# Semaphore counting convention of the per-layer signals: starting value and wait targets

A Trainium2 kernel in raw Bass, reviewed for correctness before it was run.

## The reference

~~~python
import numpy as np
import jax
import jax.numpy as jnp
def _softmax(x, axis=-1):
    return jax.nn.softmax(x, axis=axis)
def _gelu(x):
    return jax.nn.gelu(x, approximate=True)
def _silu(x):
    return jax.nn.silu(x)
def _sigmoid(x):
    return jax.nn.sigmoid(x)
def _layernorm(x, axis=-1, eps=1e-05):
    m = jnp.mean(x, axis=axis, keepdims=True)
    v = jnp.var(x, axis=axis, keepdims=True)
    return (x - m) / jnp.sqrt(v + eps)
def _scatter_add(tgt, idx, src, axis=0):
    return tgt.at[idx].add(src)
def _segment_sum(src, seg, n):
    return jax.ops.segment_sum(src, seg, n)
kernel_name = 'mk_macaron_d1_jaxref_r8_94b707'
def setup_inputs(seed: int=0):
    np.random.seed(seed)
    _w = jnp.asarray
    def _L0_attn_setup():
        import jax, jax.numpy as jnp
        import numpy as np
        EPS = 1e-08
        key = jax.random.key(seed)
        x = jax.random.normal(key, (32, 200, 128), dtype=jnp.float32)
        return {'x': x}
    _L0_attn_in = _L0_attn_setup()
    def _L0_ffn_setup():
        import jax, jax.numpy as jnp
        import numpy as np
        D_MODEL = 128
        N_HEADS = 16
        HEAD_DIM = D_MODEL // N_HEADS
        KV_LATENT = 64
        N_EXPERTS = 4
        D_HIDDEN = 4 * D_MODEL
        B, T = (2, 128)
        def rmsnorm(x, w, eps=1e-06):
            return w * (x * jax.lax.rsqrt(jnp.mean(x * x, axis=-1, keepdims=True) + eps))
        def layernorm(x, g, b, eps=1e-05):
            mu = jnp.mean(x, axis=-1, keepdims=True)
            var = jnp.mean((x - mu) ** 2, axis=-1, keepdims=True)
            return (x - mu) * jax.lax.rsqrt(var + eps) * g + b
        def apply_rope(x):
            t, d = (x.shape[2], x.shape[3])
            half = d // 2
            pos = jnp.arange(t, dtype=x.dtype)[:, None]
            inv_freq = 1.0 / 10000.0 ** (jnp.arange(half, dtype=x.dtype) / half)
            ang = pos * inv_freq[None, :]
            sin, cos = (jnp.sin(ang), jnp.cos(ang))
            x1, x2 = (x[..., :half], x[..., half:])
            return jnp.concatenate([x1 * cos - x2 * sin, x1 * sin + x2 * cos], axis=-1)
        def mla_attention(x, Wq, Wdkv, Wuk, Wuv, Wo, ln_g, ln_b):
            b, t, _ = x.shape
            q = (x @ Wq.T).reshape(b, t, N_HEADS, HEAD_DIM).transpose(0, 2, 1, 3)
            latent = layernorm(x @ Wdkv.T, ln_g, ln_b)
            k = (latent @ Wuk.T).reshape(b, t, N_HEADS, HEAD_DIM).transpose(0, 2, 1, 3)
            v = (latent @ Wuv.T).reshape(b, t, N_HEADS, HEAD_DIM).transpose(0, 2, 1, 3)
            q = apply_rope(q)
            k = apply_rope(k)
            scores = jnp.einsum('bhqd,bhkd->bhqk', q, k) / np.sqrt(HEAD_DIM)
            causal = jnp.tril(jnp.ones((t, t), dtype=bool))
            scores = jnp.where(causal, scores, -jnp.inf)
            attn = jax.nn.softmax(scores, axis=-1)
            out = jnp.einsum('bhqk,bhkd->bhqd', attn, v).transpose(0, 2, 1, 3).reshape(b, t, D_MODEL)
            return out @ Wo.T
        def moe(x, gate_w, gate_b, W1, b1, W2, b2):
            logits = x @ gate_w.T + gate_b
            top = jnp.argmax(logits, axis=-1)
            onehot = jax.nn.one_hot(top, N_EXPERTS, dtype=x.dtype)
            h = jax.nn.relu(jnp.einsum('btd,ehd->bteh', x, W1) + b1)
            y = jnp.einsum('bteh,edh->bted', h, W2) + b2
            return jnp.einsum('bted,bte->btd', y, onehot)
        key = jax.random.key(seed)
        ks = jax.random.split(key, 16)
        s = lambda fan_in: 1.0 / np.sqrt(fan_in)
        return {'x': jax.random.normal(ks[0], (B, T, D_MODEL), jnp.float32), 'norm1_w': jnp.ones((D_MODEL,), jnp.float32), 'norm2_w': jnp.ones((D_MODEL,), jnp.float32), 'Wq': jax.random.normal(ks[1], (D_MODEL, D_MODEL), jnp.float32) * s(D_MODEL), 'Wdkv': jax.random.normal(ks[2], (KV_LATENT, D_MODEL), jnp.float32) * s(D_MODEL), 'Wuk': jax.random.normal(ks[3], (D_MODEL, KV_LATENT), jnp.float32) * s(KV_LATENT), 'Wuv': jax.random.normal(ks[4], (D_MODEL, KV_LATENT), jnp.float32) * s(KV_LATENT), 'Wo': jax.random.normal(ks[5], (D_MODEL, D_MODEL), jnp.float32) * s(D_MODEL), 'ln_g': jnp.ones((KV_LATENT,), jnp.float32), 'ln_b': jnp.zeros((KV_LATENT,), jnp.float32), 'gate_w': jax.random.normal(ks[6], (N_EXPERTS, D_MODEL), jnp.float32) * s(D_MODEL), 'gate_b': jnp.zeros((N_EXPERTS,), jnp.float32), 'W1': jax.random.normal(ks[7], (N_EXPERTS, D_HIDDEN, D_MODEL), jnp.float32) * s(D_MODEL), 'b1': jnp.zeros((N_EXPERTS, D_HIDDEN), jnp.float32), 'W2': jax.random.normal(ks[8], (N_EXPERTS, D_MODEL, D_HIDDEN), jnp.float32) * s(D_HIDDEN), 'b2': jnp.zeros((N_EXPERTS, D_MODEL), jnp.float32)}
    _L0_ffn_in = _L0_ffn_setup()
    _d = {'L0_attn_x': _L0_attn_in['x'], 'L0_ffn_norm1_w': _L0_ffn_in['norm1_w'], 'L0_ffn_norm2_w': _L0_ffn_in['norm2_w'], 'L0_ffn_Wq': _L0_ffn_in['Wq'], 'L0_ffn_Wdkv': _L0_ffn_in['Wdkv'], 'L0_ffn_Wuk': _L0_ffn_in['Wuk'], 'L0_ffn_Wuv': _L0_ffn_in['Wuv'], 'L0_ffn_Wo': _L0_ffn_in['Wo'], 'L0_ffn_ln_g': _L0_ffn_in['ln_g'], 'L0_ffn_ln_b': _L0_ffn_in['ln_b'], 'L0_ffn_gate_w': _L0_ffn_in['gate_w'], 'L0_ffn_gate_b': _L0_ffn_in['gate_b'], 'L0_ffn_W1': _L0_ffn_in['W1'], 'L0_ffn_b1': _L0_ffn_in['b1'], 'L0_ffn_W2': _L0_ffn_in['W2'], 'L0_ffn_b2': _L0_ffn_in['b2']}
    _x0 = _d['L0_attn_x']
    _d['L0_attn_x'] = jax.random.normal(jax.random.fold_in(jax.random.key(seed), 1), (4, 512, 128), dtype=_x0.dtype)
    del _x0
    return _d
def reference(L0_attn_x, L0_ffn_norm1_w, L0_ffn_norm2_w, L0_ffn_Wq, L0_ffn_Wdkv, L0_ffn_Wuk, L0_ffn_Wuv, L0_ffn_Wo, L0_ffn_ln_g, L0_ffn_ln_b, L0_ffn_gate_w, L0_ffn_gate_b, L0_ffn_W1, L0_ffn_b1, L0_ffn_W2, L0_ffn_b2):
    def _L0_attn_ref(x):
        import jax, jax.numpy as jnp
        import numpy as np
        EPS = 1e-08
        norms = jnp.linalg.norm(x, axis=-1)
        dots = jnp.einsum('bil,bjl->bij', x, x)
        sim = dots / jnp.maximum(norms[:, :, None] * norms[:, None, :], EPS)
        atten = jax.nn.softmax(sim, axis=-1)
        out = jnp.einsum('bij,bjl->bil', atten, x) + x
        return out
    def _L0_ffn_ref(x, norm1_w, norm2_w, Wq, Wdkv, Wuk, Wuv, Wo, ln_g, ln_b, gate_w, gate_b, W1, b1, W2, b2):
        import jax, jax.numpy as jnp
        import numpy as np
        D_MODEL = 128
        N_HEADS = 16
        HEAD_DIM = D_MODEL // N_HEADS
        KV_LATENT = 64
        N_EXPERTS = 4
        D_HIDDEN = 4 * D_MODEL
        B, T = (2, 128)
        def rmsnorm(x, w, eps=1e-06):
            return w * (x * jax.lax.rsqrt(jnp.mean(x * x, axis=-1, keepdims=True) + eps))
        def layernorm(x, g, b, eps=1e-05):
            mu = jnp.mean(x, axis=-1, keepdims=True)
            var = jnp.mean((x - mu) ** 2, axis=-1, keepdims=True)
            return (x - mu) * jax.lax.rsqrt(var + eps) * g + b
        def apply_rope(x):
            t, d = (x.shape[2], x.shape[3])
            half = d // 2
            pos = jnp.arange(t, dtype=x.dtype)[:, None]
            inv_freq = 1.0 / 10000.0 ** (jnp.arange(half, dtype=x.dtype) / half)
            ang = pos * inv_freq[None, :]
            sin, cos = (jnp.sin(ang), jnp.cos(ang))
            x1, x2 = (x[..., :half], x[..., half:])
            return jnp.concatenate([x1 * cos - x2 * sin, x1 * sin + x2 * cos], axis=-1)
        def mla_attention(x, Wq, Wdkv, Wuk, Wuv, Wo, ln_g, ln_b):
            b, t, _ = x.shape
            q = (x @ Wq.T).reshape(b, t, N_HEADS, HEAD_DIM).transpose(0, 2, 1, 3)
            latent = layernorm(x @ Wdkv.T, ln_g, ln_b)
            k = (latent @ Wuk.T).reshape(b, t, N_HEADS, HEAD_DIM).transpose(0, 2, 1, 3)
            v = (latent @ Wuv.T).reshape(b, t, N_HEADS, HEAD_DIM).transpose(0, 2, 1, 3)
            q = apply_rope(q)
            k = apply_rope(k)
            scores = jnp.einsum('bhqd,bhkd->bhqk', q, k) / np.sqrt(HEAD_DIM)
            causal = jnp.tril(jnp.ones((t, t), dtype=bool))
            scores = jnp.where(causal, scores, -jnp.inf)
            attn = jax.nn.softmax(scores, axis=-1)
            out = jnp.einsum('bhqk,bhkd->bhqd', attn, v).transpose(0, 2, 1, 3).reshape(b, t, D_MODEL)
            return out @ Wo.T
        def moe(x, gate_w, gate_b, W1, b1, W2, b2):
            logits = x @ gate_w.T + gate_b
            top = jnp.argmax(logits, axis=-1)
            onehot = jax.nn.one_hot(top, N_EXPERTS, dtype=x.dtype)
            h = jax.nn.relu(jnp.einsum('btd,ehd->bteh', x, W1) + b1)
            y = jnp.einsum('bteh,edh->bted', h, W2) + b2
            return jnp.einsum('bted,bte->btd', y, onehot)
        x = x + mla_attention(rmsnorm(x, norm1_w), Wq, Wdkv, Wuk, Wuv, Wo, ln_g, ln_b)
        x = x + moe(rmsnorm(x, norm2_w), gate_w, gate_b, W1, b1, W2, b2)
        return x
    x = L0_attn_x
    x = x + 0.5 * _L0_ffn_ref(_layernorm(x, axis=-1), L0_ffn_norm1_w, L0_ffn_norm2_w, L0_ffn_Wq, L0_ffn_Wdkv, L0_ffn_Wuk, L0_ffn_Wuv, L0_ffn_Wo, L0_ffn_ln_g, L0_ffn_ln_b, L0_ffn_gate_w, L0_ffn_gate_b, L0_ffn_W1, L0_ffn_b1, L0_ffn_W2, L0_ffn_b2)
    x = x + _L0_attn_ref(_layernorm(x, axis=-1))
    x = x + 0.5 * _L0_ffn_ref(_layernorm(x, axis=-1), L0_ffn_norm1_w, L0_ffn_norm2_w, L0_ffn_Wq, L0_ffn_Wdkv, L0_ffn_Wuk, L0_ffn_Wuv, L0_ffn_Wo, L0_ffn_ln_g, L0_ffn_ln_b, L0_ffn_gate_w, L0_ffn_gate_b, L0_ffn_W1, L0_ffn_b1, L0_ffn_W2, L0_ffn_b2)
    return x
_drawn_inputs = setup_inputs
def setup_inputs(seed=0):
    import zlib
    import numpy as np
    out = dict(_drawn_inputs(seed))
    spreads = {'L0_ffn_norm1_w': (1.0, 0.2),
     'L0_ffn_norm2_w': (1.0, 0.2),
     'L0_ffn_ln_g': (1.0, 0.2),
     'L0_ffn_ln_b': (0.0, 0.1),
     'L0_ffn_gate_b': (0.0, 0.1),
     'L0_ffn_b1': (0.0, 0.1),
     'L0_ffn_b2': (0.0, 0.1)}
    factors = {}
    for name, (base, spread) in spreads.items():
        noise = np.random.default_rng([zlib.crc32(name.encode()), seed]).standard_normal(out[name].shape)
        drawn = base * np.exp(spread * noise) if base else spread * noise
        out[name] = jnp.asarray(drawn.astype(out[name].dtype))
    for name, factor in factors.items():
        out[name] = (out[name] * factor).astype(out[name].dtype)
    return out
~~~

## The kernel before

This version passed the check below.

Parts that the change does not touch are left out, as marked.

~~~python
from contextlib import ExitStack
import numpy as np
import concourse.bass as bass
from concourse import mybir
F32 = mybir.dt.float32
BF16 = mybir.dt.bfloat16
ALU = mybir.AluOpType
ACT = mybir.ActivationFunctionType
AX = mybir.AxisListType
P = 128
B, T, D = 4, 512, 128
NT = T // P
NH, HD = 16, 8
NPAIR = NH // 2
NG = NH // 4
LAT = 64
NE, HID = 4, 512
NC = HID // P
NCH = NE * NC
SLOT_Q = (0, 0, 0, 1, 1, 2)
SLOT_K = (0, 1, 2, 0, 1, 0)
MAXROW = 8 * len(SLOT_Q)
PCOLS = 1280
KT_AT = {0: (0, 0), 1: (512, 128), 3: (896, 384), 2: (1024, 256)}
MASKED = -1e30
SCALE = float(1.0 / np.sqrt(HD))
LN_EPS, RMS_EPS, COS_EPS = 1e-5, 1e-6, 1e-8
RECIP_CAP = 1e18
class Signal:
    def __init__(self, sem, ffn, mid=0):
        self.sem, self.ffn, self.mid = sem, ffn, mid
    def at(self, part, n):
        kind, layer, b = part
        if layer == 0:
            return b * self.ffn + n
        base = B * self.ffn + n + (self.mid if kind == "ffn" else 0)
        return b * (self.ffn + self.mid) + base
DVE_FFN, DVE_MID = 18, 9
def program(nc, x_in, out, w):
    ctx = ExitStack()
    with ctx:
        def sb(name, shape, dt=F32):
            return ctx.enter_context(nc.sbuf_tensor(name, shape, dt))
        def sem(name):
            return ctx.enter_context(nc.semaphore(name))
        def signal(name, ffn, mid=0):
            return Signal(sem(name), ffn, mid)
        between = nc.dram_tensor("between", [B, T, D], F32, kind="Internal").ap()
        q_parts_d = nc.dram_tensor("q_parts_d", [3, P, T], BF16, kind="Internal").ap()
        k_parts_d = nc.dram_tensor("k_parts_d", [3, P, T], BF16, kind="Internal").ap()
        nmax_d = nc.dram_tensor("nmax_d", [3 * NH, T], BF16, kind="Internal").ap()
        wq = sb("wq", [P, 2, P])
        wdkv = sb("wdkv", [P, LAT])
        wukv_raw = sb("wukv_raw", [LAT, 2 * P])
        lat_affine = sb("lat_affine", [LAT, P])
        wk = sb("wk", [P, 2, P])
        wv = sb("wv", [P, P])
        wo = sb("wo", [P, P])
        gate = sb("gate", [P, NE])
        gate_b = sb("gate_b", [P, NE])
        w1 = sb("w1", [P, NE * HID])
        w2 = sb("w2", [P, NCH, D])
        b1 = sb("b1", [P, NCH])
        b2 = sb("b2", [NE, D])
        relu_b1 = sb("relu_b1", [P, NCH])
        relu_b1_by_e = sb("relu_b1_by_e", [P, NCH, NE])
        idle_sum = sb("idle_sum", [P, 1])
        own_bias = sb("own_bias", [NE, D])
        n1w = sb("n1w", [P, 1])
        n2w = sb("n2w", [P, 1])
        lng = sb("lng", [LAT, 1])
        lnb = sb("lnb", [LAT, 1])
        cos = sb("cos", [P, T])
        sin = sb("sin", [P, T])
        ident = sb("ident", [P, P])
        ident_b = sb("ident_b", [P, P], BF16)
        mask_q = sb("mask_q", [P, P], BF16)
        mask_k = sb("mask_k", [P, P], BF16)
        sel_e = sb("sel_e", [NE, NE, P], BF16)
        rank = sb("rank", [P, NT, NE])
        half_pow = sb("half_pow", [P, 8])
        x = sb("x", [P, NT, D])
        u = sb("u", [P, NT, D + 1])
        n = sb("n", [P, NT, D])
        stats = sb("stats", [P, NT, 6])
        mv = sb("mv", [P, NT, 2])
        met = sb("met", [P, 1])
        zero = sb("zero", [P, 1])
        powin = sb("powin", [P, 8])
        powout = sb("powout", [P, 8])
        nT = sb("nT", [P, T])
        zn = sb("zn", [P, NT, P])
        znT = sb("znT", [P, T])
        rope_a = sb("rope_a", [P, 2, T])
        rope_b = sb("rope_b", [P, 2, T])
        qk = sb("qk", [P, 2, T])
        rest = sb("rest", [P, 2, T])
        parts = sb("parts", [P, 2, 3, T], BF16)
        qs = sb("qs", [P, NPAIR, T], BF16)
        kz = sb("kz", [P, NH, T], BF16)
        v = sb("v", [P, NT, NH, 32])
        nmax = sb("nmax", [P, NT, NH])
        nmax_rest = sb("nmax_rest", [P, NT, NH])
        nmax_parts = sb("nmax_parts", [P, NT, P], BF16)
        nmaxT = sb("nmaxT", [3 * NH, T], BF16)
        pT = sb("pT", [P, 2, 4, PCOLS])
        oT_raw = sb("oT_raw", [P, NG, T])
        recip = sb("recip", [P, NT, 4])
        o = sb("o", [P, NT, D])
        oT = sb("oT", [P, T])
        x2 = sb("x2", [P, NT, D])
        square = sb("square", [P, D])
        n2 = sb("n2", [P, NT, D])
        n2T = sb("n2T", [P, T])
        base = sb("base", [P, NT, D])
        logit = sb("logit", [P, NT, NE])
        top = sb("top", [P, NT])
        onehot = sb("onehot", [P, NT, NE])
        ohT = sb("ohT", [NE, T])
        ohT_b = sb("ohT_b", [NE, T], BF16)
        xe = sb("xe", [P, NE, T])
        hid = sb("hid", [P, 4, T])
        yT = sb("yT", [P, T])
        res = sb("res", [P, NT, D])
        rnorm = sb("rnorm", [P, NT])
        rnorm_w = sb("rnorm_w", [P, NT, P])
        rrow = sb("rrow", [P, T])
        sim = xe
        esim = hid
        SC = [ctx.enter_context(nc.psum_tensor(f"score{i}", [P, 2, 512], F32)) for i in range(2)]
        W = [ctx.enter_context(nc.psum_tensor(f"work{i}", [P, 512], F32)) for i in range(2)]
        A = [ctx.enter_context(nc.psum_tensor(f"accum{i}", [P, 512], F32)) for i in range(2)]
        loads = sem("loads")
        ones_loaded = sem("ones_loaded")
        setup_pe = sem("setup_pe")
        setup_dve = sem("setup_dve")
        setup_pool = sem("setup_pool")
        x_loaded = signal("x_loaded", 16, 0)
        pow_in = signal("pow_in", 3, 2)
        pow_out = signal("pow_out", 3, 2)
        dve_step = signal("dve_step", 0)
        pool_step = signal("pool_step", 6)
        n_ready = signal("n_ready", 1)
        u_ready = signal("u_ready", 1, 1)
        qk_ready = signal("qk_ready", 2)
        parts_ready = signal("parts_ready", 2)
        parts_stored = signal("parts_stored", 32)
        stacks_loaded = signal("stacks_loaded", 16 * 26)
        nmax_ready = signal("nmax_ready", 1)
        nmax_stored = signal("nmax_stored", 16)
        nmax_loaded = signal("nmax_loaded", 32)
        sc_full = [signal(f"sc_full{i}", 28) for i in range(2)]
        sc_free = [signal(f"sc_free{i}", 28) for i in range(2)]
        w_full = [signal(f"w_full{i}", 19, 3) for i in range(2)]
        w_free = [signal(f"w_free{i}", 19, 3) for i in range(2)]
        a_full = [signal(f"a_full{i}", 3 - i, 1) for i in range(2)]
        a_free = [signal(f"a_free{i}", 2, 1) for i in range(2)]
        n2_ready = signal("n2_ready", 1)
        onehot_ready = signal("onehot_ready", 1)
        y_step = signal("y_step", NCH)
        yT_ready = signal("yT_ready", 1)
        res_ready = signal("res_ready", 1)
        out_stored = signal("out_stored", 16)
        rnorm_ready = signal("rnorm_ready", 0, 1)
        mid_loaded = sem("mid_loaded")
        setup_steps = sem("setup_steps")
        exp_ready = signal("exp_ready", 0, 4)
        x_new = signal("x_new", 0, 1)
        dve_step.ffn, dve_step.mid = DVE_FFN, DVE_MID
        block = ctx.enter_context(nc.Block())
        (T_N, LATENT, Q, QR, T_Z, K, KR, V, T_NMAX) = range(9)
        T_OUT = 9
        T_O, WO, T_N2, LOGIT, T_OH = range(13, 18)
        MASK = 18
        HIDDEN = 22
        N_STEP = HIDDEN + NCH
        (T_U, RROW, DOTS) = range(3)
        def full(eng, part, k):
            eng.wait_ge(w_full[k % 2].sem, w_full[k % 2].at(part, k // 2 + 1))
        def free(eng, part, k):
            eng.wait_ge(w_free[k % 2].sem, w_free[k % 2].at(part, k // 2 + 1))
        @block.sync
        def _(sp):
            for dst, src in ((wq[:, 0, :], w["WqT"]), (wdkv[:, :], w["WdkvT"]), (wukv_raw[:, 0:P], w["WukT"]),
                             (wukv_raw[:, P:], w["WuvT"]), (wo[:, :], w["WoT"]), (gate[:, :], w["gateT"]),
                             (gate_b[:, :], w["gate_b"].to_broadcast([P, NE])), (b1[:, :], w["b1T"]),
                             (b2[:, :], w["b2"]), (n1w[:, :], w["n1"]), (n2w[:, :], w["n2"]), (lng[:, :], w["ln_g"]),
                             (lnb[:, :], w["ln_b"]), (cos[:, :], w["cos"]), (sin[:, :], w["sin"]),
                             (w1[:, :], w["W1T"]), (w2[:, :, :], w["W2T"])):
                sp.dma_start(dst, src).then_inc(loads, 16)
            sp.wait_ge(setup_pool, 1)
            for j in range(2):
                rows = kz[:, :, :].rearrange("r (p j) n -> r j p n", j=2)[64 * j + MAXROW:64 * j + MAXROW + 3, j]
                sp.dma_start(rows, w["ones"]).then_inc(ones_loaded, 16)
            def ffn(part):
                _, layer, b = part
                if layer == 0:
                    sp.wait_ge(res_ready.sem, res_ready.at(part, 0))
                    sp.dma_start(x[:, :, :], x_in[b].rearrange("(t p) d -> p t d", p=P)).then_inc(x_loaded.sem, 16)
                for s, (dst, q) in enumerate(((q_parts_d, 0), (k_parts_d, 1))):
                    sp.wait_ge(parts_ready.sem, parts_ready.at(part, s + 1))
                    sp.dma_start(dst.rearrange("s p n -> p s n"), parts[:, q]).then_inc(parts_stored.sem, 16)
                for i in range(2):
                    sp.wait_ge(sc_full[i].sem, sc_full[i].at(part, 0))
                sp.wait_ge(parts_stored.sem, parts_stored.at(part, 32))
                for j in range(2):
                    r = 64 * j
                    qd = q_parts_d.rearrange("s (p j d) n -> s j d p n", j=2, d=HD)
                    kd = k_parts_d.rearrange("s (p j d) n -> s j d p n", j=2, d=HD)
                    kzj = kz[:, :, :].rearrange("r (p j) n -> r j p n", j=2)
                    for s in range(6):
                        sp.dma_start(qs[r + 8 * s:r + 8 * s + 8, :, :], qd[SLOT_Q[s], j]).then_inc(stacks_loaded.sem, 16)
                    sp.dma_start(qs[r + MAXROW:r + MAXROW + 3, :, :], w["zeros"]).then_inc(stacks_loaded.sem, 16)
                for j in range(2):
                    r = 64 * j
                    for s in range(6):
                        sp.dma_start(kzj[r + 8 * s:r + 8 * s + 8, j], kd[SLOT_K[s], j]).then_inc(stacks_loaded.sem, 16)
                free(sp, part, T_NMAX)
                sp.dma_start(nmax_d, nmaxT[:, :]).then_inc(nmax_stored.sem, 16)
                sp.wait_ge(nmax_stored.sem, nmax_stored.at(part, 16))
                for j in range(2):
                    r = 64 * j + MAXROW
                    sp.dma_start(qs[r:r + 3, :, :], nmax_d.rearrange("(s p j) n -> j s p n", s=3, j=2)[j])\
                      .then_inc(nmax_loaded.sem, 16)
                sp.wait_ge(res_ready.sem, res_ready.at(part, 1))
                dst = between if layer == 0 else out
                sp.dma_start(dst[b].rearrange("(t p) d -> p t d", p=P), res[:, :, :]).then_inc(out_stored.sem, 16)
            with sp.Fori(0, B) as b:
                ffn(("ffn", 0, b))
            sp.wait_ge(out_stored.sem, 16 * B)
            with sp.Fori(0, B) as b:
                part = ("mid", 1, b)
                sp.wait_ge(res_ready.sem, res_ready.at(part, 0))
                sp.dma_start(x[:, :, :], between[b].rearrange("(t p) d -> p t d", p=P)).then_inc(mid_loaded, 16)
                ffn(("ffn", 1, b))
            sp.wait_ge(out_stored.sem, 2 * 16 * B)
        @block.gpsimd
        def _(pool):
            pool.memset(half_pow[:, :], -0.5)
            pool.memset(zero[:, :], 0.0)
            pool.memset(nmax_parts[:, :, :], 0.0)
            pool.memset(ident[:, :], 0.0)
            pool.memset(ident_b[:, :], 0.0)
            pool.memset(mask_q[:, :], 0.0)
            pool.memset(mask_k[:, :], 0.0)
            pool.memset(sel_e[:, :, :], 0.0)
            pool.memset(lat_affine[:, :], 0.0)
            pool.memset(zn[:, :, :], 0.0)
            pool.memset(kz[:, :, :], 0.0)
            pool.memset(qs[:, :, :], 0.0)
            pool.memset(v[:, :, :, :], 0.0)
            for e in range(NE):
                pool.memset(rank[:, :, e:e + 1], float(NE - e))
            pool.memset(relu_b1_by_e[:, :, :], 0.0)
            pool.memset(u[:, :, D:D + 1], 1.0).then_inc(setup_pool, 1)
            pool.wait_ge(setup_pool, 1)
            pool.memset(zn[:, :, LAT:LAT + 1], 1.0)
            pool.memset(v[:, :, :, HD:HD + 1], 1.0)
            for m in (ident, ident_b):
                pool.affine_select(out=m[:, :], in_=m[:, :], compare_op=ALU.not_equal, fill=1.0, base=0,
                                   pattern=[[-1, P]], channel_multiplier=1)
            pool.affine_select(out=mask_q[:, :], in_=mask_q[:, :], compare_op=ALU.is_ge, fill=MASKED, base=0,
                               pattern=[[-1, P]], channel_multiplier=1)
            pool.affine_select(out=mask_k[:, :], in_=mask_k[:, :], compare_op=ALU.is_ge, fill=MASKED, base=0,
                               pattern=[[1, P]], channel_multiplier=-1)
            last = pool.affine_select(out=sel_e[:, :, :], in_=sel_e[:, :, :], compare_op=ALU.not_equal, fill=1.0, base=0,
                               pattern=[[-1, NE], [0, P]], channel_multiplier=1)
            last.then_inc(setup_pool, 1)
            def power(part, k, cols):
                pool.wait_ge(pow_in.sem, pow_in.at(part, k + 1))
                pool.tensor_tensor(powout[:, 0:cols], powin[:, 0:cols], half_pow[:, 0:cols], ALU.pow)\
                    .then_inc(pow_out.sem, 1)
            def split(part, s):
                zeros = zero[:, 0:1].to_broadcast([P, T])
                pool.wait_ge(parts_stored.sem, parts_stored.at(part, 0))
                pool.wait_ge(qk_ready.sem, qk_ready.at(part, s + 1))
                pool.tensor_tensor(parts[:, s, 0, :], qk[:, s, :], zeros, ALU.add).then_inc(pool_step.sem, 1)
                pool.wait_ge(pool_step.sem, pool_step.at(part, 3 * s + 1))
                pool.tensor_tensor(rest[:, s, :], qk[:, s, :], parts[:, s, 0, :], ALU.subtract).then_inc(pool_step.sem, 1)
                pool.wait_ge(pool_step.sem, pool_step.at(part, 3 * s + 2))
                pool.tensor_tensor(parts[:, s, 1, :], rest[:, s, :], zeros, ALU.add).then_inc(pool_step.sem, 1)
                pool.wait_ge(pool_step.sem, pool_step.at(part, 3 * s + 3))
                pool.tensor_tensor(parts[:, s, 2, :], rest[:, s, :], parts[:, s, 1, :], ALU.subtract)\
                    .then_inc(parts_ready.sem, 1)
            def ffn(part):
                power(part, 0, 8)
                power(part, 1, 4)
                split(part, 0)
                split(part, 1)
                power(part, 2, 4)
            with pool.Fori(0, B) as b:
                ffn(("ffn", 0, b))
            with pool.Fori(0, B) as b:
                mid = ("mid", 1, b)
                power(mid, 0, 4)
                power(mid, 1, 4)
                ffn(("ffn", 1, b))
        @block.scalar
        def _(act):
            def copy_work(part, k, dst, src):
                full(act, part, k)
                nc.scalar.activation(dst, src, ACT.Copy).then_inc(w_free[k % 2].sem, 1)
            def ffn(part):
                copy_work(part, T_N, nT[:, :], W[T_N % 2][:, :])
                copy_work(part, T_Z, znT[:, :], W[T_Z % 2][:, :])
                full(act, part, V)
                nc.scalar.activation(v[:, :, :, 0:HD],
                                     W[V % 2][:, :].rearrange("p (t h d) -> p t h d", t=NT, d=HD), ACT.Copy)\
                    .then_inc(w_free[V % 2].sem, 1)
                full(act, part, T_NMAX)
                nc.scalar.activation(nmaxT[:, :], W[T_NMAX % 2][0:3 * NH, :].bitcast(BF16)[:, 0:T], ACT.Copy)\
                    .then_inc(w_free[T_NMAX % 2].sem, 1)
                for p in range(NPAIR):
                    g, half = p // 2, 2 * (p % 2)
                    if p % 2 == 0:
                        act.wait_ge(a_full[g % 2].sem, a_full[g % 2].at(part, g // 2))
                    for z in range(3):
                        unit = 3 * p + z
                        sc = unit % 2
                        act.wait_ge(sc_full[sc].sem, sc_full[sc].at(part, 16 + unit // 2 + 1))
                        if z < 2:
                            ins = nc.scalar.activation(pT[:, g % 2, half + z, 0:1024],
                                                       SC[sc][:, :, :].rearrange("p a n -> p (a n)"), ACT.Exp, scale=SCALE)
                        else:
                            ins = nc.scalar.activation(pT[:, g % 2, half:half + 2, 1024:PCOLS],
                                                       SC[sc][:, 0, :].rearrange("p (j n) -> p j n", j=2),
                                                       ACT.Exp, scale=SCALE)
                        ins.then_inc(sc_free[sc].sem, 1)
                copy_work(part, T_O, oT[:, :], W[T_O % 2][:, :])
                copy_work(part, T_N2, n2T[:, :], W[T_N2 % 2][:, :])
                full(act, part, T_OH)
                nc.scalar.activation(ohT[:, :], W[T_OH % 2][0:NE, :], ACT.Copy)
                nc.scalar.activation(ohT_b[:, :], W[T_OH % 2][0:NE, :], ACT.Copy).then_inc(w_free[T_OH % 2].sem, 1)
                for c in range(0, NCH, 2):
                    full(act, part, HIDDEN + c)
                    if c >= 4:
                        act.wait_ge(y_step.sem, y_step.at(part, c - 3))
                    nc.scalar.activation(hid[:, c % 4, :], W[(HIDDEN + c) % 2][:, :], ACT.Relu, bias=b1[:, c:c + 1])\
                        .then_inc(w_free[(HIDDEN + c) % 2].sem, 1)
            act.wait_ge(loads, 16 * 17)
            with act.Fori(0, B) as b:
                ffn(("ffn", 0, b))
            with act.Fori(0, B) as b:
                mid = ("mid", 1, b)
                copy_work(mid, T_U, nT[:, :], W[T_U % 2][:, :])
                copy_work(mid, RROW, rrow[:, :], W[RROW % 2][:, :])
                for t in range(NT):
                    free(act, mid, DOTS + t)
                    nc.scalar.activation(esim[:, t, :], sim[:, t, :], ACT.Exp).then_inc(exp_ready.sem, 1)
                ffn(("ffn", 1, b))
        @block.tensor
        def _(pe):
            pe.wait_ge(setup_dve, 1)
            pe.matmul(W[0][:, 0:2 * P], lat_affine[:, :], wukv_raw[:, :], start=True, stop=True).then_inc(setup_pe, 1)
            for c in range(NCH):
                pe.matmul(W[1][:, 0:1], w2[:, c, :], relu_b1[:, c:c + 1], start=(c == 0), stop=(c == NCH - 1))
            for c in range(NCH):
                last = pe.matmul(A[0][0:NE, 0:D], relu_b1_by_e[:, c, :], w2[:, c, :],
                                 start=(c == 0), stop=(c == NCH - 1))
            last.then_inc(setup_pe, 1)
            pe.wait_ge(setup_dve, 2)
            def step(part, k, emit):
                f = w_free[k % 2]
                pe.wait_ge(f.sem, f.at(part, k // 2))
                emit(W[k % 2]).then_inc(w_full[k % 2].sem, 1)
            def transposes(src):
                def emit(bank):
                    for t in range(NT):
                        last = pe.transpose(bank[:, t * P:(t + 1) * P], src(t), ident[:, :])
                    return last
                return emit
            def product(lhsT, rhs, cols):
                return lambda bank: pe.matmul(bank[:, 0:cols], lhsT, rhs, start=True, stop=True)
            def by_token(src, weight, cols):
                def emit(bank):
                    for t in range(NT):
                        last = pe.matmul(bank[:, t * cols:(t + 1) * cols], src[:, t * P:(t + 1) * P], weight,
                                         start=True, stop=True)
                    return last
                return emit
            def max_unit(part, unit):
                p, qt = unit // NT, unit % NT
                sc, cols = unit % 2, (qt + 1) * P
                pe.wait_ge(sc_free[sc].sem, sc_free[sc].at(part, unit // 2))
# ... lines 385 to 389 left out
            def key_tile(bank, at, p, h, kt):
                q0 = kt * P
                pe.matmul(bank[:, at:at + T - q0], kz[:, h, q0:q0 + P], qs[:, p, q0:T], start=True, stop=False)
                return pe.matmul(bank[:, at:at + P], ident_b[:, :], mask_k[:, :], start=False, stop=True)
            def score_unit(part, unit):
                p, z = unit // 3, unit % 3
                sc = unit % 2
                pe.wait_ge(sc_free[sc].sem, sc_free[sc].at(part, 16 + unit // 2))
                if z < 2:
# ... lines 399 to 401 left out
                    last = key_tile(SC[sc][:, 1], 384, p, h, 3)
                else:
                    key_tile(SC[sc][:, 0], 0, p, 2 * p, 2)
                    last = key_tile(SC[sc][:, 0], 256, p, 2 * p + 1, 2)
# ... lines 406 to 420 left out
            def turn_out(part, g):
                pe.wait_ge(a_free[g % 2].sem, a_free[g % 2].at(part, g // 2 + 1))
                step(part, T_OUT + g, transposes(lambda t: oT_raw[:, g, t * P:(t + 1) * P]))
            def ffn(part):
                pe.wait_ge(n_ready.sem, n_ready.at(part, 1))
                step(part, T_N, transposes(lambda t: n[:, t, :]))
# ... lines 427 to 435 left out
                step(part, V, by_token(znT, wv[:, :], P))
                pe.wait_ge(stacks_loaded.sem, stacks_loaded.at(part, stacks_loaded.ffn))
                for unit in range(NPAIR * NT):
                    max_unit(part, unit)
                pe.wait_ge(nmax_ready.sem, nmax_ready.at(part, 1))
                def turn_max(bank):
                    for t in range(NT):
                        last = pe.transpose(bank[:, :].bitcast(BF16)[:, t * P:(t + 1) * P], nmax_parts[:, t, :],
                                            ident_b[:, :])
                    return last
                step(part, T_NMAX, turn_max)
                free(pe, part, V)
# ... lines 448 to 466 left out
                def turn_onehot(bank):
                    for t in range(NT):
                        last = pe.transpose(bank[0:NE, t * P:(t + 1) * P], onehot[:, t, :], ident[:, :])
                    return last
                step(part, T_OH, turn_onehot)
                free(pe, part, T_OH)
# ... lines 473 to 490 left out
                last.then_inc(a_full[0].sem, 1)
            def mid(part):
                pe.wait_ge(u_ready.sem, u_ready.at(part, 1))
                step(part, T_U, transposes(lambda t: u[:, t, 0:D]))
                pe.wait_ge(rnorm_ready.sem, rnorm_ready.at(part, 1))
                def norm_rows(bank):
                    for t in range(NT):
                        last = pe.matmul(bank[:, t * P:(t + 1) * P], rnorm_w[:, t, :], ident[:, :], start=True, stop=True)
                    return last
                step(part, RROW, norm_rows)
                free(pe, part, T_U)
# ... lines 502 to 513 left out
            with pe.Fori(0, B) as b:
                ffn(("ffn", 0, b))
            with pe.Fori(0, B) as b:
                mid(("mid", 1, b))
                ffn(("ffn", 1, b))
        @block.vector
        def _(dve):
            V_ = nc.vector
# ... lines 522 to 568 left out
            def layer_norm(part, k):
                moments(lambda t: x[:, t, :], D)
                if part[0] == "ffn":
                    V_.tensor_scalar(powin[:, 4:8], mv[:, :, 1], 1.0 + RMS_EPS, RMS_EPS * LN_EPS, ALU.mult, ALU.add)
                V_.tensor_scalar(powin[:, 0:4], mv[:, :, 1], LN_EPS, None, ALU.add).then_inc(pow_in.sem, 1)
                dve.wait_ge(pow_out.sem, pow_out.at(part, k + 1))
                if part[0] == "ffn":
                    for t in range(NT):
                        ins = V_.tensor_scalar(n[:, t, :], x[:, t, :], mv[:, t, 0:1], powout[:, 4 + t:5 + t],
# ... lines 578 to 584 left out
            def rope(part, s, k):
# ... lines 586 to 592 left out
                V_.tensor_tensor(qk[:, s, :], rope_a[:, s, :], rope_b[:, s, :], ALU.add).then_inc(qk_ready.sem, 1)
            def ffn(part):
                if part[1] == 0:
                    begin(part)
                    dve.wait_ge(x_loaded.sem, x_loaded.at(part, 16))
                else:
                    begin(part)
                    dve.wait_ge(x_new.sem, x_new.at(part, 0))
# ... lines 601 to 644 left out
                for t in range(NT):
                    ins = V_.tensor_tensor_reduce(square[:, :], x2[:, t, :], x2[:, t, :], 1.0 / D, RMS_EPS,
                                                  ALU.mult, ALU.add, powin[:, t:t + 1])
                    if t == NT - 1:
                        ins.then_inc(pow_in.sem, 1)
                    else:
                        then(ins)
                V_.scalar_tensor_tensor(out=base[:, :, :], in0=x2[:, :, :], scalar=0.5, in1=x[:, :, :],
                                        op0=ALU.mult, op1=ALU.add)
                dve.wait_ge(pow_out.sem, pow_out.at(part, 3))
# ... lines 655 to 662 left out
                for last in (False, True):
# ... lines 664 to 666 left out
                    if last:
                        ins.then_inc(onehot_ready.sem, 1)
                    else:
                        then(ins)
                        then(V_.tensor_tensor(logit[:, :, :], onehot[:, :, :], rank[:, :, :], ALU.mult))
# ... lines 672 to 686 left out
                V_.scalar_tensor_tensor(out=res[:, :, :], in0=A[0][:, :].rearrange("p (t d) -> p t d", t=NT), scalar=0.5,
                                        in1=base[:, :, :], op0=ALU.mult, op1=ALU.add).then_inc(res_ready.sem, 1)
                assert Chain.n == DVE_FFN, Chain.n
            def mid(part):
                b = part[2]
                begin(part)
                dve.wait_ge(mid_loaded, b * 16 + 16)
                layer_norm(part, 0)
                for t in range(NT):
                    ins = V_.tensor_tensor_reduce(square[:, :], u[:, t, 0:D], u[:, t, 0:D], 1.0, 0.0,
                                                  ALU.mult, ALU.add, powin[:, t:t + 1])
                    if t == NT - 1:
                        ins.then_inc(pow_in.sem, 1)
                    else:
                        then(ins)
                dve.wait_ge(pow_out.sem, pow_out.at(part, 2))
# ... lines 703 to 726 left out
            with dve.Fori(0, B) as b:
                ffn(("ffn", 0, b))
            with dve.Fori(0, B) as b:
                mid(("mid", 1, b))
                ffn(("ffn", 1, b))
def rope_tables():
    half = HD // 2
    inv_freq = (np.float32(1.0) / np.power(np.float32(10000.0), np.arange(half, dtype=np.float32) / np.float32(half)))
    angle = np.arange(T, dtype=np.float32)[None, :] * inv_freq.astype(np.float32)[:, None]
    rows = np.tile(angle.astype(np.float64), (P // half, 1))
    return np.cos(rows).astype(np.float32), np.sin(rows).astype(np.float32)
def kernel(**inputs):
    import numpy as _np
# ... lines 740 to 759 left out
    args = {k[3:]: nc.dram_tensor(k, a.shape, _mybir.dt.from_np(a.dtype), kind="ExternalInput").ap()
            for k, a in arrays.items()}
    out = nc.dram_tensor("out_0", (B, T, D), F32, kind="ExternalOutput").ap()
    program(nc, args.pop("x"), out, args)
    r = _run(nc, [arrays], core_ids=[0])
    return r.results[0]["out_0"]
~~~

## The change

Every loop signal starts from a count of one instead of zero, so that no wait in the loops has the target zero. `signal` records each `Signal` in a list, the sync engine adds one to every recorded semaphore before its first DMA, and `Signal.at` adds one to each target. The order between the engines, the data they move and the arithmetic stay as they were.

~~~diff
--- before.py
+++ after.py
@@ -31,10 +31,10 @@
         self.sem, self.ffn, self.mid = sem, ffn, mid
     def at(self, part, n):
         kind, layer, b = part
         if layer == 0:
-            return b * self.ffn + n
-        base = B * self.ffn + n + (self.mid if kind == "ffn" else 0)
+            return b * self.ffn + n + 1
+        base = B * self.ffn + n + 1 + (self.mid if kind == "ffn" else 0)
         return b * (self.ffn + self.mid) + base
 DVE_FFN, DVE_MID = 18, 9
 def program(nc, x_in, out, w):
     ctx = ExitStack()
@@ -42,10 +42,12 @@
         def sb(name, shape, dt=F32):
             return ctx.enter_context(nc.sbuf_tensor(name, shape, dt))
         def sem(name):
             return ctx.enter_context(nc.semaphore(name))
+        signals = []
         def signal(name, ffn, mid=0):
-            return Signal(sem(name), ffn, mid)
+            signals.append(Signal(sem(name), ffn, mid))
+            return signals[-1]
         between = nc.dram_tensor("between", [B, T, D], F32, kind="Internal").ap()
         q_parts_d = nc.dram_tensor("q_parts_d", [3, P, T], BF16, kind="Internal").ap()
         k_parts_d = nc.dram_tensor("k_parts_d", [3, P, T], BF16, kind="Internal").ap()
         nmax_d = nc.dram_tensor("nmax_d", [3 * NH, T], BF16, kind="Internal").ap()
@@ -180,8 +182,10 @@
         def free(eng, part, k):
             eng.wait_ge(w_free[k % 2].sem, w_free[k % 2].at(part, k // 2 + 1))
         @block.sync
         def _(sp):
+            for s in signals:
+                sp.sem_inc(s.sem, 1)
             for dst, src in ((wq[:, 0, :], w["WqT"]), (wdkv[:, :], w["WdkvT"]), (wukv_raw[:, 0:P], w["WukT"]),
                              (wukv_raw[:, P:], w["WuvT"]), (wo[:, :], w["WoT"]), (gate[:, :], w["gateT"]),
                              (gate_b[:, :], w["gate_b"].to_broadcast([P, NE])), (b1[:, :], w["b1T"]),
                              (b2[:, :], w["b2"]), (n1w[:, :], w["n1"]), (n2w[:, :], w["n2"]), (lng[:, :], w["ln_g"]),
~~~

## The check

The check is the build for the chip, then a run in the instruction-level simulator with its race detector on. The run must end, and the outputs must be finite and agree with the reference within bounds. The ways it can end:

A. it passes
B. a data race: two accesses to the same memory (SBUF, PSUM or DRAM) that nothing orders, a PSUM bank conflict among them
C. a semaphore race: a wait that different increments can meet, or an increment or clear that is not ordered with a wait and can change what the wait sees
D. deadlock or hang: instructions wait on each other for ever, whether the build finds the cycle, the simulator stops, or the run times out
E. NaN or inf turns up in an output or on the way
F. wrong values: finite, but they differ from the reference by more than the check allows
G. a read of memory that was never written or still holds another tile's data, or an access out of bounds
H. the build refuses the kernel: no space, an operand or instruction that the hardware rules do not allow, or a check of the builder such as low-precision accumulation
I. the chip stops the program with an error

## The review, before the run

**Coverage of the offset.** All loop signals, the two-bank lists included, come from `signal(...)`, so each is in `signals` before the Block is built. `sp.sem_inc(s.sem, 1)` raises each once, outside the Fori loops. `at` adds one in both branches. For `pow_in` (3, 2), the last layer-0 target is 3·3+3+1 = 13, against 1+12 delivered. The first mid target is 4·3+1+1 = 14, met by the next increment. `x_new` in layer 1 asks for b+2, against 1+(b+1). Plain `sem` counters (`loads`, `ones_loaded`, `mid_loaded`, `setup_*`) get neither offset and stay consistent.

**Can another increment stand in for SP's?** This needs an engine to raise a signal before SP's `sem_inc`.
- DVE touches its signals only after `dve.wait_ge(x_loaded.sem, x_loaded.at(part, 16))`, which is 17 on trip 0. The x DMA is issued after all the `sem_inc` instructions in SP's program order, so DVE's later increments follow them.
- PE starts at `n_ready` ≥ 2, which needs DVE's increment.
- Pool starts at `pow_in` ≥ 2.
- ACT starts behind `loads`, whose DMAs also follow the increments, and then waits for PE's `w_full`.
- The setup phase on PE, as shown, uses only plain semaphores.

No first increment is concurrent with SP's on the same semaphore.

**Deadlock.** Waits that were zero on trip 0 now ask for one, among them `w_free`, `sc_free`, `a_full`, `parts_stored`, `res_ready`, and `sc_full` on SP. SP supplies that one before it waits on anything. Its own wait `res_ready.at(part, 0)` = 1 is already met. No cycle appears.

**DMA semaphores.** `x_loaded`, `parts_stored`, `stacks_loaded`, `nmax_stored`, `nmax_loaded` and `out_stored` now hold 1 at their first DMA. The Trainium skill, "DMA: Bandwidth & Descriptors", says a DMA semaphore should be dedicated, be zero at first use and be waited on in multiples of 16. This departs from that advice. The arithmetic still holds where `at` is used: 1+16, 1+32 and 1+416 all need every DMA increment. A builder check on mixed increments is possible, but no line shown suggests one.

**Least trusted place.** Two waits bypass `at`: `sp.wait_ge(out_stored.sem, 16 * B)` and `sp.wait_ge(out_stored.sem, 2 * 16 * B)`. Full completion is now 65 and 129, while they still ask for 64 and 128.
- If a DMA adds 16 at once, the counts go 1, 17, 33, 49, 65. Then 64 is reached only by the fourth store, and 128 only by the eighth.
- If increments arrive singly, as the same skill page describes for the chip, the wait can pass with one share of the fourth store outstanding. The first load then reads `between[0]`, which that store does not touch.
- `between[3]` is loaded after `res_ready` from a later trip. DVE must guard `res` in that trip; that guard lies in omitted lines, presumably through `out_stored.at(part, 0)` = 65.
- The final wait could let the program end one share early on the chip. An instruction-level run that completes a DMA as one event does not show this.

These two waits are a real weakness and should become 16·B+1 and 2·16·B+1.

**Untouched areas.** Shapes, dtypes, PSUM banks, matmul groups, initial memory and numerics are unchanged from the passing version. The loop variable `s` over `signals` clashes with nothing, since `ffn` binds its own. The register targets gain only a constant.

**Remaining doubts.** An omitted line could use a raw `.sem` target. The race detector could treat a threshold inside a DMA's 16 as ambiguous. The builder could refuse `sem_inc` on a DMA semaphore.

Chances: A 0.62, B 0.06, C 0.16, D 0.04, E 0.01, F 0.02, G 0.01, H 0.06, I 0.02.

Forecast: A

## The result

The version failed with a semaphore race.

~~~text
SemaphoreRace: SP (I-188) waits for semaphore $136 out_stored >= 64, which can be met part-way through SP (I-183) (incremented it to 65): on hardware the wait may pass before all of it has landed.
~~~

## The repair

A later version passed the same check. Against the failing version:

~~~diff
--- before.py
+++ after.py
@@ -225,25 +225,25 @@
                 for j in range(2):
                     r = 64 * j + MAXROW
                     sp.dma_start(qs[r:r + 3, :, :], nmax_d.rearrange("(s p j) n -> j s p n", s=3, j=2)[j])\
                       .then_inc(nmax_loaded.sem, 16)
                 sp.wait_ge(res_ready.sem, res_ready.at(part, 1))
                 dst = between if layer == 0 else out
                 sp.dma_start(dst[b].rearrange("(t p) d -> p t d", p=P), res[:, :, :]).then_inc(out_stored.sem, 16)
             with sp.Fori(0, B) as b:
                 ffn(("ffn", 0, b))
-            sp.wait_ge(out_stored.sem, 16 * B)
+            sp.wait_ge(out_stored.sem, 16 * B + 1)
             with sp.Fori(0, B) as b:
                 part = ("mid", 1, b)
                 sp.wait_ge(res_ready.sem, res_ready.at(part, 0))
                 sp.dma_start(x[:, :, :], between[b].rearrange("(t p) d -> p t d", p=P)).then_inc(mid_loaded, 16)
                 ffn(("ffn", 1, b))
-            sp.wait_ge(out_stored.sem, 2 * 16 * B)
+            sp.wait_ge(out_stored.sem, 2 * 16 * B + 1)
         @block.gpsimd
         def _(pool):
             pool.memset(half_pow[:, :], -0.5)
             pool.memset(zero[:, :], 0.0)
             pool.memset(nmax_parts[:, :, :], 0.0)
             pool.memset(ident[:, :], 0.0)
             pool.memset(ident_b[:, :], 0.0)
             pool.memset(mask_q[:, :], 0.0)
             pool.memset(mask_k[:, :], 0.0)
~~~

## Which parts matter

Each of these was run through the same check:

- only the part of the repair at lines 234 to 234 (from `sp.wait_ge(out_stored.sem, 16 * B)`) of the failing version: failed with a semaphore race, as before
- only the part of the repair at lines 240 to 240 (from `sp.wait_ge(out_stored.sem, 2 * 16 * B)`) of the failing version: failed with a semaphore race, as before

## Why

The change gives every semaphore made by `signal(...)` a starting count of one, through `sp.sem_inc(s.sem, 1)`, and moves the targets to match inside `Signal.at`. Two of the sync engine's waits on such a semaphore do not go through `at`:

- `sp.wait_ge(out_stored.sem, 16 * B)`
- `sp.wait_ge(out_stored.sem, 2 * 16 * B)`

Both kept targets that suit a semaphore starting at zero. `out_stored` is made by `signal("out_stored", 16)`, so it is in the list and receives the extra one.

With B = 4, the only increments of `out_stored` in the printed lines, besides the extra one, are 16 per store of `res`. In the first loop the full counts are 1, 17, 33, 49 and 65. The first raw wait asks for 64. That value is no full count. It lies inside the last step, from 49 to 65, and, with the earlier stores complete, is reached after fifteen of that store's sixteen units.

This matches the tool's message: `out_stored >= 64`, met part-way through SP (I-183), which "incremented it to 65". The message gives no source line. The semaphore name and the value 64 fit the wait after the first loop and the store at the end of `ffn`.

In the second loop the counts run 81, 97, 113 and 129. The final wait asks for 128, inside the step from 113 to 129, so it has the same fault. Before the change the full counts were 64 and 128, so both waits needed every unit.

The repair changes these two lines to `16 * B + 1` and `2 * 16 * B + 1`. The targets become 65 and 129, which are met only when all four or all eight stores have delivered all their units. For these two waits this is a cure and does more than silence the check, because they again mean that every store has landed.

The partial runs show that both lines are needed. With only the first line repaired, the check still failed with a semaphore race. With only the second repaired, it failed too. The message texts of those runs are not printed. By the arithmetic they are the 128 wait and the 64 wait respectively.

The rest of the change did not have to be altered for this check. `sem_inc` on DMA semaphores, the `+ 1` in `at` and the list `signals` all stand in the version that passed. Waits built by `at`, such as `parts_stored.at(part, 32)` or `nmax_stored.at(part, 16)`, move with the offset and stay on full counts. `loads` and `mid_loaded` are plain semaphores and have no offset.

Leaving `out_stored` out of the offset, with a matching exception in `at`, should also align the counts (not run).

The evidence does not settle which data would be affected. That depends partly on how `res` is guarded before DVE rewrites it, which is in lines left out.

## On a chip

The wait is really too weak on a chip: the Trainium skill, "DMA: Bandwidth & Descriptors", says each DMA engine adds its own one as its share lands, so 64 of 65 can be seen with one share of a store still outstanding. For the final wait this would let the sync engine pass its last instruction before all of `out` has landed; whether wrong output would follow was not run, and no line shown says what else would hold the program's end. For the first wait, the load of `between[0]` would be at risk only if the missing share belonged to the first store, which the guard on `res` in the omitted lines decides. The same page asks that a DMA semaphore be zero at its first DMA; the repaired version still starts these at one, and nothing printed here tests that on a chip.

## The review in hindsight

The review found the cause exactly: "Full completion is now 65 and 129, while they still ask for 64 and 128". It named both lines and the repair that later passed, yet it forecast A and gave C only 0.16.

The step that went wrong is "An instruction-level run that completes a DMA as one event does not show this." It assumed that the detector judges only the values the simulated counter happens to take. The check runs with a race detector, and a semaphore race covers a wait that can be met by the wrong increments. Its own numbers, 49 < 64 < 65, together with its remark that increments can arrive singly, already described such a wait.

It returned to the point among the remaining doubts ("a threshold inside a DMA's 16 as ambiguous") without letting it change the forecast.

Its account of the `at` targets and of SP's first increments agrees with the repaired version passing.

## What to carry to other kernels

When a semaphore's starting value or counting rule changes, list every wait on it and recompute each target, above all the waits that write a number directly and bypass the shared helper. For a DMA semaphore, check whether its start is zero at the first DMA, as the skill page asks, and that each target equals a full count, the start plus a multiple of 16. A target between two full counts can be met before the data has landed, and the race detector refused it here even though the count was only one off.
